# A change to a kernel

A Trainium2 kernel in raw Bass. Each change is traced through the code before it is run; then its result is given, and at the end why.

## The inputs

From the reference program:

~~~python
kernel_name = 'mk_decoder_postln_d2_seqx_r4_bc47c2'
~~~

The reference program's inputs, by name, type and shape:

~~~text
x: float32 [8, 100, 256]
ctx_1024: float32 [8, 361, 256]
mask_Bx1xSxS2_ik1: int32 [8, 1, 100, 361]
L0_attn_Wa_w: float32 [64, 256]
L0_attn_Wa_b: float32 [64]
L0_attn_B_w: float32 [64, 256]
L0_attn_C_w: float32 [256, 64]
L0_attn_D_w: float32 [256, 256]
L0_xattn_Wq: float32 [256, 256]
L0_xattn_bq: float32 [256]
L0_xattn_Wk: float32 [256, 256]
L0_xattn_bk: float32 [256]
L0_xattn_Wv: float32 [256, 256]
L0_xattn_bv: float32 [256]
L0_xattn_Wo: float32 [256, 256]
L0_xattn_bo: float32 [256]
L0_ffn_gate_w: float32 [8, 256]
L0_ffn_expert_w: float32 [8, 256, 256]
L0_ffn_expert_b: float32 [8, 256]
L0_ffn_combine_w: float32 [256, 256]
L1_attn_norm_w: float32 [4, 256]
L1_attn_W_in: float32 [4, 1024, 256]
L1_attn_conv_w: float32 [4, 512, 4]
L1_attn_conv_b: float32 [4, 512]
L1_attn_W_x: float32 [4, 96, 512]
L1_attn_W_dt: float32 [4, 512, 64]
L1_attn_b_dt: float32 [4, 512]
L1_attn_A_log: float32 [4, 512, 16]
L1_attn_D: float32 [4, 512]
L1_attn_W_out: float32 [4, 256, 512]
L1_xattn_Wq: float32 [256, 256]
L1_xattn_bq: float32 [256]
L1_xattn_Wk: float32 [256, 256]
L1_xattn_bk: float32 [256]
L1_xattn_Wv: float32 [256, 256]
L1_xattn_bv: float32 [256]
L1_xattn_Wo: float32 [256, 256]
L1_xattn_bo: float32 [256]
L1_ffn_clip_x: float32 [1]
L1_ffn_clip_down: float32 [1]
L1_ffn_w_gate: float32 [704, 256]
L1_ffn_w_up: float32 [704, 256]
L1_ffn_w_down: float32 [256, 704]
~~~

## The kernel

This version passes the check below. Parts that the changes do not touch are left out, as marked.

~~~python
from contextlib import ExitStack
import concourse.bass as bass
from concourse import mybir
ALU = mybir.AluOpType
ACT = mybir.ActivationFunctionType
F32 = mybir.dt.float32
BF16 = mybir.dt.bfloat16
I32 = mybir.dt.int32
AX = mybir.AxisListType
RMAX = bass.bass_isa.ReduceOp.max
B, S, D = 8, 100, 256
SK = 361
T = B * S
P = 128
KD = D // P
NST = 64
# ... lines 17 to 19 left out
E, TOP = 8, 2
# ... lines 21 to 26 left out
GT = GB * S
I = 704
# ... lines 29 to 36 left out
SET_EXP_TANH = 0
# ... lines 38 to 50 left out
SLOWEST = 1e-27
AT = {
    "K": (0, 1),
    "K1": (6, 7),
    "V0": (2, 3, 4),
# ... lines 56 to 61 stand in the diff
    "N1": 6,
    "N1e": 8,
    "XT": 9,
    "LG": 10,
    "G": 11,
    "E": (10, 11, 12, 13),
# ... lines 68 to 142 left out
        self.eng, self.sem, self.n = eng, sem, 0
# ... lines 144 to 148 left out
class Region:
    def __init__(self, tensor, at=0):
        self.t, self.at = tensor, at
    def take(self, *shape, dtype=F32):
        n = 1
        for s in shape:
            n *= s
        words = n if dtype != BF16 else (n + 1) // 2
        a = self.t[:, self.at:self.at + words]
        self.at += words
        if dtype != F32:
            a = a.bitcast(dtype)
        if len(shape) == 2:
            a = a.rearrange("p (a b) -> p a b", a=shape[0])
        elif len(shape) == 3:
            a = a.rearrange("p (a b c) -> p a b c", a=shape[0], b=shape[1])
        elif len(shape) == 4:
            a = a.rearrange("p (a b c d) -> p a b c d", a=shape[0], b=shape[1], c=shape[2])
        return a
class AttnRows:
# ... lines 169 to 180 left out
    def take_queries(self, region):
        self.x1 = region.take(2, D)
        self.x2T = region.take(2, KD * S)
        self.mk = region.take(2, SK, dtype=I32)
        self.mb = region.take(2, SK + 1, dtype=BF16)
        self.vm = region.take(2, SK)
def decoder(nc, inp, out):
    ctx = ExitStack()
    with ctx:
        def sem(name):
            return ctx.enter_context(nc.semaphore(name))
        def sb(name, shape, dt=F32):
            return ctx.enter_context(nc.sbuf_tensor(name, shape, dt))
        ps = ctx.enter_context(nc.psum_tensor("ps", [P, 8, 512], F32))
        psf = ps[:, :, :].rearrange("p k n -> p (k n)")
        x_tok = sb("x_tok", [S, B, D])
        xm = sb("xm", [S, B, D])
        ident = sb("ident", [P, P])
        identb = sb("identb", [P, P], BF16)
        cst = sb("cst", [P, 4])
        ones_row = sb("ones_row", [1, P])
        wq, wk, wv = (sb(n, [P, KD, D]) for n in ("wq", "wk", "wv"))
        wo = sb("wo", [P, 4, D])
        bq, bk = sb("bq", [P, KD]), sb("bk", [P, KD])
        bvb, bob = sb("bvb", [P, D]), sb("bob", [S, D])
        head8, head_rows = sb("head8", [P, H // KD]), sb("head_rows", [P, 2])
        stat = sb("stat", [P, 4, 24])
        WORDS = 45400
        arena = sb("arena", [P, WORDS])
        front = Region(arena)
        front_rows = AttnRows()
        front_rows.take_inputs(front)
        front_rows.take_scores(front)
        front_rows.take_results(front)
        front_rows.take_queries(front)
        qT_in = front.take(KD, T)
        xT0 = front.take(KD, T)
        hst = front.take(T)
        dec = front.take(T)
        wa, wb = front.take(KD, NST), front.take(KD, NST)
        cw_, dw_ = front.take(D), front.take(KD, D)
# ... lines 222 to 228 stand in the diff
        so = front.take(2, 2 * D)
        mx = front.take(2, D)
        mxT = front.take(2, KD * S)
        ltri = front.take(E, E)
        cmp1, cmp2, probs = front.take(E, E), front.take(E, E), front.take(2, E)
        spread = front.take(P)
# ... lines 235 to 242 left out
        assert front.at <= mam.at
# ... lines 244 to 248 left out
        tail = Region(arena, max(mam.at, front.at))
# ... lines 250 to 271 left out
        wg_q, wu_q = ffn.take(IC, D, dtype=BF16), ffn.take(IC, D, dtype=BF16)
        wd_q = ffn.take(KD, I, dtype=BF16)
        wgT, wuT = ffn.take(KD, I, dtype=BF16), ffn.take(KD, I, dtype=BF16)
        wdT = ffn.take(IC, D, dtype=BF16)
        xT5 = ffn.take(KD, T)
        xqT = ffn.take(KD, T, dtype=BF16)
# ... lines 278 to 280 left out
        hh = ffn.take(IC, T)
        hq = ffn.take(IC, T, dtype=BF16)
        sil = ffn.take(2, GT)
        sdb = ffn.take(D)
        fo = ffn.take(4, D)
# ... lines 286 to 292 stand in the diff
        ab_full, dec_ready, h_ready, y_full, z1_ready, xt_full, xt_ready, xo_ready = (sem(n) for n in (
            "ab_full", "dec_ready", "h_ready", "y_full", "z1_ready", "xt_full", "xt_ready", "xo_ready"))
        z1_out = sem("z1_out")
        hstat = sb("hstat", [P, 2, 5, QUAD])
# ... lines 297 to 303 stand in the diff
            k, r = divmod(g - at, H)
            return (k + 1,) if r == 0 and 0 <= k + 1 < B else ()
        def fin(g, at):
            k, r = divmod(g - at, H)
            return (k - 1,) if r == 0 and 0 <= k - 1 < B else ()
        def keys_at(g, layer):
            for c in range(KD):
                for b in pre(g, AT["K"][c]):
                    if b != 1 or layer == 0:
                        yield b, c
                if layer == 1 and g == AT["K1"][c]:
                    yield 1, c
        def values_at(g, layer):
            for kc in range(KC):
                for b in pre(g, AT["V0"][kc]):
                    if b == 0:
                        yield b, kc
                for b in pre(g, AT["V"][layer][kc]):
# ... lines 322 to 327 left out
        class Attn:
            def __init__(self, layer, rows):
                self.layer = layer
                self.steps = STEPS if layer == 0 else STEPS[H:]
# ... lines 332 to 345 left out
                n = f"a{layer}_"
                self.ctx_in = [sem(n + "ctx_in0"), sem(n + "ctx_in1")]
                self.prod_full = sem(n + "prod_full")
# ... lines 349 to 363 left out
                self.place = {k: n for n, k in enumerate(self.order())}
            def order(self):
                L0 = self.layer == 0
                for g in self.steps:
                    n, i = divmod(g - QUAD, QUAD)
                    if i and has_quad(n):
                        yield n // QUADS, f"T{n % QUADS}{i - 1}"
                    for b, c in keys_at(g, self.layer):
# ... lines 372 to 413 left out
            def wait_full(self, eng, b, name):
                if (b, name) not in self.place:
                    p_full(eng, ROUNDS - 1, "a" + name)
                else:
                    eng.wait_ge(self.prod_full, self.place[b, name] + 1)
            def wait_free(self, eng, b, name):
# ... lines 420 to 423 left out
                if self.layer == 1 and k in (1, 2):
# ... lines 425 to 438 left out
        def load_attn(sp, layer):
            for dst, name in ((wq, "Wq"), (wk, "Wk"), (wv, "Wv"), (wo, "Wo"), (bq, "bq"), (bk, "bk")):
                sp.dma_start(dst[:], inp[f"L{layer}_{name}"]).then_inc(ld_attn, 16)
            sp.dma_start(bvb[:, :], inp[f"L{layer}_bv"].to_broadcast([P, D])).then_inc(ld_attn, 16)
            sp.dma_start(bob[:, :], inp[f"L{layer}_bo"].to_broadcast([S, D])).then_inc(ld_attn, 16)
        def load_ctx(sp, a, b, par):
            if b >= 2:
                a.wait_full(sp, b - 2, "V2")
            sp.dma_start(a.ctxT[:, par], inp["ctxT"][b]).then_inc(a.ctx_in[par], 16)
            if a.layer == 1:
                if b >= 2:
                    sp.wait_ge(a.mask_ready, b - 1)
                sp.dma_start(a.mk[0:S, par], inp["mask"][b]).then_inc(a.ctx_in[par], 16)
# ... lines 452 to 472 left out
        def norm_root(pool, par, many=1):
            G_ = nc.gpsimd
# ... lines 475 to 481 left out
            mark(G_.tensor_scalar(v, var, LN_EPS, 1.0, ALU.add, ALU.mult), 1)
            mark(G_.tensor_tensor(y, v, cst[0:S, 3:4].rearrange("p (o a) -> p o a", o=1).to_broadcast([S, many, 1]),
                                  ALU.pow), 2)
            mark(G_.tensor_tensor(t, y, y, ALU.mult), 3)
            mark(G_.tensor_tensor(t, t, v, ALU.mult), 4)
            mark(G_.tensor_scalar(t, t, -0.5, 1.5, ALU.mult, ALU.add), 5)
            G_.tensor_tensor(y, y, t, ALU.mult).then_inc(n_root, 1)
        def norm_end(dve, par, z, dst, done, again=False):
            norms.ended += not again
            st = stat[0:S, par]
# ... lines 492 to 497 stand in the diff
                name=nc.get_next_instruction_name(), act_func_set_id=which, engine=mybir.EngineType.Activation))
        def mm(outp, lhsT, rhs, first, last):
            return nc.tensor.matmul(outp, lhsT, rhs, start=first, stop=last)
        def pe_k(pe, a, b, par, c):
            if c == 0:
                half = 8 * (a.layer + 1)
# ... lines 504 to 507 left out
            for k in range(KD):
                last = mm(o, wk[:, k, c * P:(c + 1) * P], a.ctxT[:, par, k], k == 0, k == KD - 1)
            last.then_inc(a.made(b, n), 1)
        def pe_v(pe, a, b, par, kc):
            n = f"V{kc}"
            a.wait_free(pe, b, n)
            o = ps[0:rows(kc), a.bank(b, n), 0:D]
            for k in range(KD):
                last = mm(o, a.ctxT[:, par, k, kc * P:kc * P + rows(kc)], wv[:, k, :], k == 0, k == KD - 1)
            last.then_inc(a.made(b, n), 1)
        def pe_q(pe, a, b, par):
# ... lines 519 to 524 stand in the diff
                    last = mm(o, wq[:, k, c * P:(c + 1) * P], rhs, k == 0, k == KD - 1)
                last.then_inc(a.made(b, n), 1)
        def head_of(qd, i):
# ... lines 528 to 533 stand in the diff
                for name in ("K1", "Q0", "Q1"):
                    a.wait_read(pe, b, name)
                if a.layer == 1:
                    pe.wait_ge(a.mask_ready, b + 1)
            if a.layer == 1 and n == 0:
# ... lines 539 to 541 left out
            for i in range(QUAD):
                r = slice(32 * i, 32 * i + 32)
                last = mm(ps[0:S, i, 0:SK], a.qm[r, par, qd], a.kT[r, par, qd // 2], True, a.layer == 0)
            if a.layer == 1:
                for i in range(QUAD):
                    last = mm(ps[0:S, i, 0:SK], identb[0:S, 0:S], a.mb[0:S, par, 0:SK], False, True)
            last.then_inc(a.s_full, 1)
        def pe_probs(pe, a, n, r):
            b, qd = divmod(n, QUADS)
            name = f"T{qd}{r}"
# ... lines 552 to 558 left out
            last.then_inc(a.prod_full, 1)
        def pe_values(pe, a, n):
            b, qd = divmod(n, QUADS)
            for r in range(KC):
                a.wait_read(pe, b, f"T{qd}{r}")
# ... lines 564 to 566 left out
            for kc in range(KC):
                for i in range(QUAD):
                    last = mm(ps[32 * i:32 * i + 32, 4, qd * S:(qd + 1) * S],
# ... lines 570 to 572 left out
        def pe_sums(pe, a, b):
            pe.wait_ge(a.cT_ready, b + 1)
            a.wait_free(pe, b, "SM")
            mm(ps[:, a.bank(b, "SM"), 0:4 * S], spread, a.cT[:, b % 2], True, True).then_inc(a.prod_full, 1)
        def pe_o(pe, a, b, par):
            if a.layer == 0:
# ... lines 579 to 582 left out
            for qd in range(4):
                last = mm(ps[0:S, a.bank(b, "O"), 0:D], a.cT[:, par, qd * S:(qd + 1) * S], wo[:, qd, :], qd == 0, qd == 3)
            last.then_inc(a.prod_full, 1)
# ... lines 586 to 591 left out
        def pe_logits(pe, a, b, par):
            a.wait_read(pe, b, "XT")
            a.wait_free(pe, b, "LG")
            for k in range(KD):
                last = mm(ps[0:S, a.bank(b, "LG"), 0:E], a.x2T[:, par, k * S:(k + 1) * S], gatew[:, k], k == 0, k == KD - 1)
            last.then_inc(a.prod_full, 1)
# ... lines 598 to 609 stand in the diff
            for k in range(KD):
                last = mm(ps[0:S, a.bank(b, "CM"), 0:D], mxT[:, par, k * S:(k + 1) * S], cmw[:, k, :], k == 0, k == KD - 1)
            last.then_inc(a.prod_full, 1)
        def pe_attn(pe, a, steps):
            for g in steps:
                n, i = divmod(g, QUAD)
                if i == 0:
                    if has_quad(n):
                        pe_scores(pe, a, n)
                    if a.layer == 1 and n < 2:
# ... lines 620 to 624 left out
                for b, c in keys_at(g, a.layer):
                    pe_k(pe, a, b, b % 2, c)
                for b, kc in values_at(g, a.layer):
                    pe_v(pe, a, b, b % 2, kc)
                if a.layer == 0:
                    for b in pre(g, AT["Q"]):
# ... lines 631 to 650 left out
                    for j in range(E // 2):
                        for b in fin(g, AT["E"][j]):
# ... lines 653 to 658 left out
                else:
                    for b in pre(g, AT["1XT"]):
                        pe.wait_ge(a.in_ready, b + 1)
                        pe_turn(pe, a, b, "XT", a.x1[0:S, b % 2])
                    for b in pre(g, AT["1Q"]):
                        a.wait_read(pe, b, "XT")
                        pe_q(pe, a, b, b % 2)
                    for b in fin(g, AT["1O"]):
                        pe_o(pe, a, b, b % 2)
                    if g == H * B + 6:
                        pe_ffn_weights(pe)
# ... lines 670 to 675 stand in the diff
                pe.wait_ge(xt_ready, b - 1)
            elif b == 0:
                pe.wait_ge(h_ready, G)
                pe.wait_ge(consts, N_CONST)
            for k in range(KD):
                last = nc.tensor.transpose(ps[:, 2 + b % 2, k * S:(k + 1) * S], x_tok[:, b, k * P:(k + 1) * P],
                                           ident[0:S, 0:S])
            last.then_inc(xt_full, 1)
# ... lines 684 to 696 left out
        def act_probs(act, a, n, r):
            b, qd = divmod(n, QUADS)
            name = f"T{qd}{r}"
# ... lines 700 to 703 left out
        def act_turn(act, a, b, name, dst, scale=1.0):
            a.wait_full(act, b, name)
            nc.scalar.activation(dst, ps[:, a.bank(b, name), 0:KD * S], ACT.Copy, scale=scale).then_inc(a.freed(b, name), 1)
        def act_attn(act, a, steps):
            for g in steps:
# ... lines 709 to 716 left out
                for b, c in keys_at(g, a.layer):
                    act_k(act, a, b, b % 2, c)
                if a.layer == 0:
# ... lines 720 to 733 left out
                    if g == AHEAD["aS"]:
                        table(act, SET_SILU)
                        am_silu(act, 0, 0)
                        table(act, SET_EXP_TANH)
# ... lines 738 to 742 left out
                    if g == AHEAD["aD"]:
                        table(act, SET_SOFTPLUS)
                        am_soft_first(act)
                        table(act, SET_EXP_TANH)
                    for b in fin(g, AT["XT"]):
                        act_turn(act, a, b, "XT", a.x2T[:, b % 2])
                    for b in fin(g, AT["LG"]):
                        st = stat[0:S, b % 2]
                        act.wait_ge(a.lg_ready, b + 1)
                        nc.scalar.activation(probs[0:S, b % 2], ps[0:S, a.bank(b, "LG"), 0:E], ACT.Exp,
                                             bias=st[:, 12:13], scale=1.0,
                                             accum_out=st[:, 13:14]).then_inc(a.freed(b, "LG"), 1)
                    for j in range(E // 2):
                        for b in fin(g, AT["E"][j]):
                            a.wait_full(act, b, f"E{j}")
                            wait(act, a.so_free, b * 4 + j - 1)
                            nc.scalar.activation(so[0:S, j % 2], ps[0:S, a.bank(b, f"E{j}"), :], ACT.Tanh,
# ... lines 760 to 762 left out
                else:
# ... lines 764 to 766 left out
                    for b in pre(g, AT["1XTc"]):
# ... lines 768 to 775 left out
        def act_xt(act, b):
            act.wait_ge(xt_full, b + 1)
            nc.scalar.activation(qT_in[:, :, b * S:(b + 1) * S],
                                 ps[:, 2 + b % 2, 0:KD * S].rearrange("p (k t) -> p k t", k=KD),
                                 ACT.Copy).then_inc(xt_ready, 1)
# ... lines 781 to 787 left out
        def gp_residual(pool, a, b):
            pool.wait_ge(a.in_ready, b + 1)
            nc.gpsimd.tensor_tensor(x_tok[:, b, :], a.x1[0:S, b % 2], bob[:, :], ALU.add).then_inc(xo2, 1)
        def pool_attn(pool, a):
            for g in a.steps:
                n, i = divmod(g, QUAD)
                if a.layer == 1 and i == 0 and has_quad(n - 1):
                    pool_scale(pool, a, n - 1, 2, 2)
# ... lines 796 to 801 stand in the diff
                    if g == AHEAD["gN"]:
                        gm_root_first(pool)
                        gm_rates(pool, 0)
                    if g == AHEAD["gD"]:
                        for c in range(CD):
# ... lines 807 to 810 left out
                else:
                    for b in pre(g, AT["1x"]):
                        norm_root(pool, b % 2)
                    for b in pre(g, AT["1xe"]):
                        gp_residual(pool, a, b)
                    for b in fin(g, AT["1N"]):
# ... lines 817 to 848 stand in the diff
            ffn_pool(pool)
        def dve_v(dve, a, b, par, kc):
            n = f"V{kc}"
            r = rows(kc)
            a.wait_full(dve, b, n)
            if kc == 0:
                wait(dve, a.av_full, (b - 1) * QUADS)
            nc.vector.tensor_tensor(a.vv[0:r, par, kc * H:(kc + 1) * H, 0:DK],
                                    ps[0:r, a.bank(b, n), 0:D].rearrange("p (h d) -> p h d", h=H),
                                    bvb[0:r, :].rearrange("p (h d) -> p h d", h=H), ALU.add).then_inc(a.freed(b, n), 1)
        def dve_q(dve, a, b, par):
            for c in range(KD):
                n = f"Q{c}"
                a.wait_full(dve, b, n)
                nc.vector.scalar_tensor_tensor(
                    a.qm[:, par, 2 * c:2 * c + 2],
                    ps[:, a.bank(b, n), 0:S].rearrange("p (o t) -> p o t", o=1).to_broadcast([P, 2, S]), bq[:, c:c + 1],
                    head_rows[:, :].rearrange("p (h o) -> p h o", o=1).to_broadcast([P, 2, S]), ALU.add,
                    ALU.mult).then_inc(a.freed(b, n), 1)
        def dve_scale(dve, a, n, i, k):
            dve.wait_ge(a.exp_ready, n * QUAD + i + k)
            st = hstat[0:S, n % 2]
            if a.layer == 0:
# ... lines 872 to 895 left out
        def dve_sums(dve, a, b):
            a.wait_full(dve, b, "SM")
            c = a.cT[:, b % 2]
            nc.vector.scalar_tensor_tensor(c, ps[:, a.bank(b, "SM"), 0:4 * S], 2.0, c, ALU.add,
                                           ALU.mult).then_inc(a.freed(b, "SM"), 1)
        def dve_gates(dve, a, b, par):
# ... lines 902 to 906 left out
            pj = pr.rearrange("p (o j) -> p o j", o=1).to_broadcast([S, E, E])
            pe_ = pr.rearrange("p (e o) -> p e o", o=1).to_broadcast([S, E, E])
# ... lines 909 to 911 left out
            step(nc.vector.tensor_tensor(cmp1[0:S], cmp1[0:S], cmp2[0:S], ALU.add))
            step(nc.vector.tensor_reduce(st[:, 16:24], cmp1[0:S], AX.X, ALU.add))
            step(nc.vector.scalar_tensor_tensor(pr, st[:, 16:24], float(TOP), pr, ALU.is_lt, ALU.mult))
        def dve_mix(dve, a, b, par, j):
            m, pr = mx[0:S, par], probs[0:S, par]
            dve.wait_ge(a.th_ready, b * 4 + j + 1)
            nc.vector.scalar_tensor_tensor(so[0:S, j % 2], so[0:S, j % 2], 1.0, ps[0:S, a.bank(b, f"E{j}"), :],
                                           ALU.add, ALU.mult).then_inc(a.freed(b, f"E{j}"), 1)
            a.wait_read(dve, b, f"E{j}")
            for e in (2 * j, 2 * j + 1):
# ... lines 922 to 925 left out
                ins = nc.vector.scalar_tensor_tensor(m, src, pr[:, e:e + 1], m, ALU.mult, ALU.add)
                if e % 2:
                    ins.then_inc(a.so_free, 1)
                    dve.wait_ge(a.so_free, b * 4 + j + 1)
                else:
                    step(ins)
# ... lines 932 to 939 stand in the diff
            norm_start(b % 2, z)
        def query_rows(dve, a, b):
            t = a.x1[0:S, b % 2]
            p_read(dve, ROUNDS - G + b // GB, f"O{b % GB // 2}")
            if b >= 2:
                a.wait_read(dve, b - 2, "XT")
                dve.wait_ge(xo2, b - 1)
            step(nc.vector.tensor_tensor(t, x_tok[:, b, :], xm[:, b, :], ALU.add))
            norm_start(b % 2, t)
        def dve_attn(dve, a, steps):
            V = nc.vector
            for g in steps:
                dve_quad(dve, a, g)
                if a.layer == 1:
                    for b in pre(g, 2):
                        dve_mask(dve, a, b, b % 2)
                for b, kc in values_at(g, a.layer):
                    dve_v(dve, a, b, b % 2, kc)
                if a.layer == 0:
                    for b in pre(g, AT["Qc"]):
# ... lines 960 to 969 left out
                    for b in fin(g, AT["LG"]):
                        a.wait_full(dve, b, "LG")
                        V.tensor_reduce(stat[0:S, b % 2, 12:13], ps[0:S, a.bank(b, "LG"), 0:E], AX.X, ALU.max,
# ... lines 973 to 975 left out
                    for j in range(E // 2):
                        for b in fin(g, AT["M"][j]):
                            dve_mix(dve, a, b, b % 2, j)
                    for b in fin(g, AT["N2"]):
                        z = a.zt[0:S, b % 2]
                        a.wait_full(dve, b, "CM")
                        V.tensor_tensor(z, ps[0:S, a.bank(b, "CM"), 0:D], a.x2[0:S, b % 2],
                                        ALU.add).then_inc(a.freed(b, "CM"), 1)
                        a.wait_read(dve, b, "CM")
                        norm_start(b % 2, z)
                    for b in fin(g, AT["N2e"]):
                        norm_end(dve, b % 2, a.zt[0:S, b % 2], x_tok[:, b, :], a.y_ready)
                        dve.wait_ge(a.y_ready, b + 1)
                        V.tensor_copy(xm[:, b, :], x_tok[:, b, :]).then_inc(a.out_ready, 1)
                else:
                    for b in pre(g, AT["1x"]):
                        query_rows(dve, a, b)
                    for b in pre(g, AT["1xe"]):
# ... lines 994 to 998 left out
                    for b in pre(g, AT["1Qc"]):
# ... lines 1000 to 1006 left out
                    for b in fin(g, AT["1A"]):
# ... lines 1008 to 1010 left out
                        V.tensor_copy(x_tok[:, b, :], a.x2[0:S, b % 2]).then_inc(a.out_ready, 1)
# ... lines 1012 to 1077 left out
        def sp_weights(sp, l):
            sp.dma_start(w_in, inp["w_in"][l]).then_inc(ld_w, 16)
            sp.dma_start(w_x, inp["w_x"][l]).then_inc(ld_w, 16)
            sp.dma_start(w_dt[0:RK, :], inp["w_dt"][l]).then_inc(ld_w, 16)
            sp.dma_start(small, inp["small"][l]).then_inc(ld_w, 16)
            sp.dma_start(dsk[:, l % 2], inp["dsk"][l]).then_inc(ld_w, 16)
        def sp_outputs(sp, l):
            sp.dma_start(w_out, inp["w_out"][l]).then_inc(ld_wo, 16)
# ... lines 1086 to 1129 left out
        def pm_turn(pe, m):
            pe.wait_ge(m_h, m + 1)
            for k in range(KD):
# ... lines 1133 to 1136 left out
                last.then_inc(p_made(m, f"T{k}"), 1)
# ... lines 1138 to 1153 left out
        def pm_dt(pe, m, c):
# ... lines 1155 to 1158 left out
            mm(ps[:, p_bank(m, n), 0:GT], w_dt[0:RK, c * P:(c + 1) * P], dbc[0:RK, :], True, True).then_inc(p_made(m, n), 1)
# ... lines 1160 to 1183 left out
        def guest_pe(pe, u):
            a = attn[1]
            for c in range(KD):
                if u == LAST["pK"][c]:
                    if c == 0:
                        pe.wait_ge(ld_attn, 2 * 16 * N_ATTN)
# ... lines 1190 to 1417 left out
        def gm_rstd(pool, m):
            s = msq[0:S]
            t, r0, tmp = s[:, 12:16], s[:, 8:12], s[:, 16:20]
            pool.wait_ge(m_rs, m + 1)
            nc.gpsimd.tensor_scalar(t, s[:, 0:4], 1.0 / D, LN_EPS, ALU.mult, ALU.add).then_inc(m_rstd, 1)
            nc.gpsimd.tensor_tensor(tmp, r0, r0, ALU.mult).then_inc(m_rstd, 1)
# ... lines 1424 to 1426 left out
            nc.gpsimd.tensor_scalar(tmp, tmp, -0.5, 1.5, ALU.mult, ALU.add).then_inc(m_rstd, 1)
            pool.wait_ge(m_rstd, 5 * m + 4)
            nc.gpsimd.tensor_tensor(nrm4[0:S, :], r0, tmp, ALU.mult).then_inc(m_rstd, 1)
        def gm_root_first(pool):
            s = msq[0:S]
            t, r0, tmp = s[:, 12:16], s[:, 8:12], s[:, 16:20]
            power = cst[0:S, 3:4].to_broadcast([S, GB])
            pool.wait_ge(m_rs, 1)
            nc.gpsimd.tensor_scalar(t, s[:, 0:4], 1.0 / D, LN_EPS, ALU.mult, ALU.add).then_inc(m_root, 1)
            pool.wait_ge(m_root, 1)
            nc.gpsimd.tensor_tensor(r0, t, power, ALU.pow).then_inc(m_root, 1)
            pool.wait_ge(m_root, 2)
            nc.gpsimd.tensor_tensor(tmp, r0, r0, ALU.mult).then_inc(m_root, 1)
# ... lines 1440 to 1442 left out
            nc.gpsimd.tensor_scalar(tmp, tmp, -0.5, 1.5, ALU.mult, ALU.add).then_inc(m_root, 1)
            pool.wait_ge(m_root, 5)
            nc.gpsimd.tensor_tensor(nrm4[0:S, :], r0, tmp, ALU.mult).then_inc(m_rstd, 5)
# ... lines 1446 to 1526 left out
        def vm_unit(dve, unit):
# ... lines 1528 to 1530 left out
            for h in range(2):
# ... lines 1532 to 1536 left out
                if on_dve(unit):
                    nc.vector.tensor_tensor_scan(a, a, bx[:, unit % BX, w], 0.0, ALU.mult, ALU.add).then_inc(m_scan, 1)
# ... lines 1539 to 1541 left out
                else:
                    nc.vector.tensor_tensor_scan(y, a, bx[:, unit % BX, w], 0.0, ALU.mult, ALU.add).then_inc(m_scan, 1)
# ... lines 1544 to 1571 left out
        xo2 = sem("xo2")
        def attn1_sync(sp):
# ... lines 1574 to 1578 left out
            for dst, name in ((wg_f[0:IP], "w_gate"), (wu_f[0:IP], "w_up"), (wd_f, "w_down")):
                sp.dma_start(dst, inp[name]).then_inc(ld_ffn, 16)
            sp.dma_start(clip[:, :], inp["clip"].to_broadcast([P, 2])).then_inc(ld_ffn, 16)
# ... lines 1582 to 1648 left out
        def pe_peak(pe, k):
# ... lines 1650 to 1652 left out
            mm(ps[:, 7, P:P + 1], ones_row[:, :], top[:, k:k + 1], True, True).then_inc(f_amaxed, 1)
# ... lines 1654 to 1691 left out
        def ffn_act(act):
            act.wait_ge(ld_ffn, 16 * 4)
            nc.scalar.activation(clip[:, :], clip[:, :], ACT.Sigmoid).then_inc(f_sig, 1)
# ... lines 1695 to 1720 left out
        def quantise_weight(dve, part):
# ... lines 1722 to 1725 left out
            if part == 0:
                if w == 0:
                    dve.wait_ge(ld_ffn, 16 * 4)
# ... lines 1729 to 1732 left out
            for c in range((part - 1) * n // 2, part * n // 2):
                vstep.mark(V.tensor_scalar(f[:, c], f[:, c], inv[:, c:c + 1], ROUND, ALU.mult, ALU.add))
            h = slice((part - 1) * n // 2, part * n // 2)
            vstep.settle()
            step(V.tensor_scalar(f[:, h], f[:, h], ROUND + QMAX, ROUND - QMAX - 1, ALU.min, ALU.max))
            V.tensor_scalar(q[:, h], f[:, h], -ROUND, None, ALU.add).then_inc(f_wq, 1)
# ... lines 1739 to 1747 left out
        def ffn_dve(dve):
# ... lines 1749 to 1755 left out
            for g in range(G):
                x = xT5[:, :, g * GT:(g + 1) * GT]
                step(V.tensor_scalar(x, x, rx, ROUND, ALU.mult, ALU.add))
# ... lines 1759 to 1774 left out
            for n in range(FU):
                g, c = divmod(n, IC)
                h = hh[0:IP, c, g * GT:(g + 1) * GT]
                V.tensor_scalar(h, h, rhx[0:IP], ROUND, ALU.mult, ALU.add).then_inc(f_r1, 1)
            dve.wait_ge(f_sdb, 1)
            step(V.tensor_scalar(sdb[0:S, :], ps[0:S, 6, 0:D], shx[0:S], None, ALU.mult))
            for b in range(B):
# ... lines 1782 to 1786 left out
                step(V.tensor_tensor(z, z, x_tok[:, b, :], ALU.add))
# ... lines 1788 to 1792 left out
            ffn_out(dve, B - 1)
        def ffn_out(dve, b):
            if b >= 4:
                dve.wait_ge(f_stored[b % 4], 16 * (b // 4))
            norm_end(dve, b % 4, zs[b % 4], fo[0:S, b % 4], f_out, b % 2 == 1)
# ... lines 1798 to 1837 stand in the diff
            pe.wait_ge(ld_attn, 16 * N_ATTN)
            pe_attn(pe, a, EARLY)
# ... lines 1840 to 1846 stand in the diff
            ffn_pe(pe)
# ... lines 1848 to 1854 stand in the diff
                nc.scalar.activation(
# ... lines 1856 to 1868 stand in the diff
            ffn_act(act)
        @block.gpsimd
        def _(pool):
            z = nc.gpsimd.memset
            z(ident[:, :], 0.0).then_inc(pool_steps, 1)
# ... lines 1874 to 1876 left out
            for m in (ident, identb):
                nc.gpsimd.affine_select(out=m[:, :], in_=m[:, :], compare_op=ALU.not_equal, fill=1.0, base=0,
                                        pattern=[[-1, P]], channel_multiplier=1).then_inc(consts, 1)
            nc.gpsimd.affine_select(out=ltri, in_=ltri, compare_op=ALU.is_ge, fill=1.0, base=0,
                                    pattern=[[-1, E], [1, E]], channel_multiplier=0).then_inc(consts, 1)
            z(cst[:, 0:1], LN_EPS).then_inc(consts, 1)
            z(cst[:, 1:2], 1.0).then_inc(consts, 1)
            z(cst[:, 2:3], 1.5).then_inc(consts, 1)
            z(ones_row[:, :], 1.0).then_inc(consts, 1)
            z(dec[0:NST, :], 0.0).then_inc(consts, 1)
            z(front_rows.es[:, :, :], 0.0).then_inc(consts, 1)
            z(front_rows.vv[:, :, :, :], 0.0).then_inc(consts, 1)
            z(head8[:, :], DK ** -0.5).then_inc(consts, 1)
            z(spread, 0.0).then_inc(consts, 1)
            z(cst[:, 3:4], -0.5).then_inc(consts, 1)
            pool.wait_ge(consts, 13)
            z(front_rows.vv[:, :, :, DK:DK + 1], 1.0).then_inc(consts, 1)
            nc.gpsimd.affine_select(out=spread.rearrange("p (i d) -> p i d", i=QUAD),
                                    in_=spread.rearrange("p (i d) -> p i d", i=QUAD),
                                    compare_op=ALU.not_equal, fill=-1.0, base=-DK, pattern=[[-32, QUAD], [0, 32]],
                                    channel_multiplier=1).then_inc(consts, 1)
            nc.gpsimd.affine_select(out=head8[:, :], in_=head8[:, :], compare_op=ALU.is_ge, fill=0.0, base=0,
                                    pattern=[[-DK, H // KD]], channel_multiplier=1).then_inc(consts, 1)
            pool.wait_ge(consts, 16)
            nc.gpsimd.affine_select(out=head8[:, :], in_=head8[:, :], compare_op=ALU.is_ge, fill=0.0,
                                    base=DK - 1, pattern=[[DK, H // KD]], channel_multiplier=-1).then_inc(consts, 1)
            pool_front(pool)
        @block.vector
        def _(dve):
            a = attn[0]
            dve.wait_ge(consts, N_CONST)
            step(nc.vector.tensor_reduce(head_rows[:, :], head8[:, :].rearrange("p (i e) -> p e i", e=2), AX.X, ALU.add))
            for g in range(G):
                dve.wait_ge(dec_ready, g + 1)
# ... lines 1911 to 1922 stand in the diff
                    norm_end(dve, 1 - b % 2, a.zt[0:S, 1 - b % 2], x_tok[:, b - 1, :], z1_out)
# ... lines 1924 to 1930 stand in the diff
            ffn_dve(dve)
def kernel(**inputs):
    import numpy as np
    import concourse.bacc as bacc
# ... lines 1935 to 1941 left out
    def heads_padded(w):
        o = np.zeros((4, 32, 2, 2, D), w.dtype)
        o[:, :DK] = w.reshape(2, 4, 2, DK, D).transpose(1, 3, 0, 2, 4)
        return o.reshape(P, 4, D)
    lay = {
        "xT": chunked(a["x"].reshape(T, D).T),
        "x_tok": a["x"].transpose(1, 0, 2),
        "WaT": chunked(a["L0_attn_Wa_w"].T), "BwT": chunked(a["L0_attn_B_w"].T),
        "Wab": a["L0_attn_Wa_b"].reshape(NST, 1), "CwT": a["L0_attn_C_w"].T, "DwT": chunked(a["L0_attn_D_w"].T),
        "ctxT": a["ctx_1024"].transpose(0, 2, 1).reshape(B, KD, P, SK).transpose(0, 2, 1, 3),
        "mask": a["mask_Bx1xSxS2_ik1"].reshape(B, S, SK),
        "gateT": chunked(a["L0_ffn_gate_w"].T),
        "expT": chunked(a["L0_ffn_expert_w"].reshape(E * D, D).T),
        "exb": a["L0_ffn_expert_b"].reshape(1, E * D),
        "combT": chunked(a["L0_ffn_combine_w"].T),
# ... lines 1957 to 1971 left out
    for n in (0, 1):
        for m in ("Wq", "Wk", "Wv", "Wo"):
            w = a[f"L{n}_xattn_{m}"]
            w = w.T if n == 0 else w
# ... lines 1976 to 1982 left out
    for name, v in lay.items():
        v = np.ascontiguousarray(v)
        arrays[f"in_{name}"] = v
        aps[name] = nc.dram_tensor(f"in_{name}", v.shape, mybir.dt.from_np(v.dtype), kind="ExternalInput").ap()
    out = nc.dram_tensor("out_0", (B, S, D), F32, kind="ExternalOutput").ap()
# ... lines 1988 to 1990 left out
~~~

## The check

Each version is built for the chip and then run in the instruction-level simulator with its race detector on. The run must end, and the outputs must be finite and agree with the reference within bounds. A version can fail by a data race, a semaphore race, a deadlock, NaN or inf, wrong values, a read of memory that it has not written, or a refusal by the build. The simulator fills memory that was never written with NaN and refuses most reads of bytes that still belong to an earlier tile. The race detector takes semaphore waits and drains, with what follows from them, as order. Queue order serves between TensorE's matmuls and transposes, except in the row-tile case below; on another engine it does not order a compute instruction's write after an earlier compute instruction's read, whatever the distance. It also counts as data races, when nothing orders them, two engines on one PSUM bank and 32-partition quadrant, reads included; two matmuls from different row tiles of one tiling mode into one bank and quadrant; and two Pool instructions in which different Q7 cores both read or both write the same 16 partitions, the cores being counted from each operand's start partition. A wait on an engine's compute instruction covers its earlier compute instructions. Most reads of SBUF or PSUM bytes last written under another tensor's name are refused, padding included.

## Change 1, to the kernel above

~~~diff
--- before.py
+++ after.py
@@ -56,6 +56,7 @@
     "V": ((8, 18, 19), (10, 13, 14)),
     "Q": 9,
     "Qc": 9,
+    "xo": 14,
     "C": 4,
     "SM": 5,
     "O": 6,
@@ -222,7 +223,8 @@
         wab = front.take(1)
         gatew = front.take(KD, E)
         exw = front.take(KD, E * D)
-        exb = front.take(E * D)
+        exb = front.take(E * D // P)
+        exp3 = front.take(3, E * D // P, dtype=BF16)
         exb3 = front.take(E * D, dtype=BF16)
         ones3 = front.take(S, dtype=BF16)
         cmw = front.take(KD, D)
@@ -286,7 +288,10 @@
         assert idle.at <= idle_end, (idle.at, idle_end)
         assert ffn.at <= idle_start, (ffn.at, idle_start)
         bc_dram = nc.dram_tensor("bc_scratch", (G, 2, NS, GT), F32)
-        ld_ssm, ld_attn, ld_moe, ld_ffn = (sem(n) for n in ("ld_ssm", "ld_attn", "ld_moe", "ld_ffn"))
+        exb_dram = nc.dram_tensor("exb_scratch", (3, E * D), BF16)
+        ld_attn, ld_moe, ld_ffn = (sem(n) for n in ("ld_attn", "ld_moe", "ld_ffn"))
+        ld_ab, ld_x1, ld_wab, ld_cd, ld_tok = (sem(n) for n in ("ld_ab", "ld_x1", "ld_wab", "ld_cd", "ld_tok"))
+        ld_exb, exb_out, exb_back = sem("ld_exb"), sem("exb_out"), sem("exb_back")
         consts = sem("consts")
         dve_steps, act_steps, pool_steps = sem("dve_steps"), sem("act_steps"), sem("pool_steps")
         n_stat, n_step, n_root = sem("n_stat"), sem("n_step"), sem("n_root")
@@ -297,7 +302,8 @@
         anyv = sb("anyv", [P, 4])
         astep, vstep = Steps(nc.scalar, act_steps), Steps(nc.vector, dve_steps)
         N_CONST = 17
-        N_ATTN, N_MOE = 8, 4
+        N_ATTN, N_MOE = 8, 3
+        YBANK, YBEHIND = (4, 5, 0, 1, 4, 0, 1, 4), (None, None, None, None, 0, 2, 3, 4)
         STEPS = range(-H, H * (B + 1) + 6)
         EARLY, REST = STEPS[:5], STEPS[5:]
         def pre(g, at):
@@ -492,6 +498,7 @@
             dve.wait_ge(n_root, norms.ended)
             nc.vector.tensor_scalar(dst, z, st[:, 6:7], st[:, 9:10], ALU.subtract, ALU.mult).then_inc(done, 1)
         held = sb("held", [1, 1])
+        warm = sb("warm", [1, 1])
         a_bias = sem("a_bias")
         def table(act, which):
             act.add_instruction(mybir.InstLoadActFuncSet(
@@ -519,6 +526,8 @@
             for c in range(KD):
                 n = f"Q{c}"
                 a.wait_free(pe, b, n)
+                if a.layer == 0:
+                    pe.wait_ge(xt_ready, b + 1)
                 o = ps[:, a.bank(b, n), 0:S]
                 for k in range(KD):
                     rhs = (qT_in[:, k, bass.ds(b * S, S)] if a.layer == 0 else a.x2T[:, par, k * S:(k + 1) * S])
@@ -528,6 +537,8 @@
             c, e = divmod(qd, 2)
             return 8 * c + 2 * i + e
         def pe_scores(pe, a, n):
+            if a.layer == 0 and n == 0:
+                pe.wait_ge(xt_ready, B)
             b, qd = divmod(n, QUADS)
             par = b % 2
             if qd == 0:
@@ -598,12 +609,12 @@
         def pe_experts(pe, a, b, par, j):
             n = f"E{j}"
             if b == 0 and j == 0:
-                pe.wait_ge(a_bias, 10)
+                pe.wait_ge(exb_back, 16)
             a.wait_free(pe, b, n)
             o = ps[0:S, a.bank(b, n), :]
             for k in range(KD):
                 mm(o, a.x2T[:, par, k * S:(k + 1) * S], exw[:, k, j * 2 * D:(j + 1) * 2 * D], k == 0, False)
-            mm(o, ones3[0:65, :], exb3[0:65, j * 2 * D:(j + 1) * 2 * D], False, True).then_inc(a.prod_full, 1)
+            mm(o, ones3[0:3, :], exb3[0:3, j * 2 * D:(j + 1) * 2 * D], False, True).then_inc(a.prod_full, 1)
         def pe_combine(pe, a, b, par):
             a.wait_read(pe, b, "MT")
             a.wait_free(pe, b, "CM")
@@ -670,6 +681,11 @@
                     for b in fin(g, AT["1FT"]):
                         pe.wait_ge(a.x_ready, b + 1)
                         pe_turn(pe, a, b, "FT", a.x2[0:S, b % 2])
+        def pe_direct(pe, b):
+            if YBEHIND[b] is not None:
+                pe.wait_ge(z1_ready, YBEHIND[b] + 1)
+            for k in range(KD):
+                mm(ps[0:S, YBANK[b], 0:D], xT0[:, k, b * S:(b + 1) * S], dw_[:, k, :], k == 0, False)
         def pe_xt(pe, b):
             pe.wait_ge(z1_out, b + 1)
             if b >= 2:
@@ -796,6 +812,9 @@
                 if a.layer == 1 and i == 2 and has_quad(n):
                     pool_scale(pool, a, n, 0, 2)
                 if a.layer == 0:
+                    for b in pre(g, AT["xo"]):
+                        pool.wait_ge(xt_full, b + 1)
+                        nc.gpsimd.tensor_tensor(x_tok[:, b, :], x_tok[:, b, :], bob[:, :], ALU.add).then_inc(xo_ready, 1)
                     for at in ("N1", "N2"):
                         for b in fin(g, AT[at]):
                             norm_root(pool, b % 2)
@@ -817,32 +836,24 @@
                         norm_root(pool, b % 2)
         def pool_bias_parts(pool):
             G_ = nc.gpsimd
-            def cast(n, r0, r1):
-                G_.tensor_scalar(exb3[r0:r1, :], exb[r0:r1, :], 1.0, 1.0, ALU.mult, ALU.mult).then_inc(a_bias, 1)
+            def cast(k, n):
+                G_.tensor_scalar(exp3[:, k], exb, 1.0, 1.0, ALU.mult, ALU.mult).then_inc(a_bias, 1)
                 pool.wait_ge(a_bias, n)
-            def left(n, r0, r1):
-                G_.tensor_tensor(exb[r0:r1, :], exb[r0:r1, :], exb3[r0:r1, :], ALU.subtract).then_inc(a_bias, 1)
+            def left(k, n):
+                G_.tensor_tensor(exb, exb, exp3[:, k], ALU.subtract).then_inc(a_bias, 1)
                 pool.wait_ge(a_bias, n)
-            G_.memset(ones3[0:65, :], 0.0).then_inc(a_bias, 1)
-            for k, r in enumerate((0, 32, 64)):
-                pool.wait_ge(a_bias, k + 1)
-                G_.memset(ones3[r:r + 1, :], 1.0).then_inc(a_bias, 1)
-            pool.wait_ge(a_bias, 4)
-            pool.wait_ge(ld_moe, 16 * N_MOE)
-            cast(5, 0, 65)
-            left(6, 0, 65)
-            cast(7, 32, 64)
-            cast(8, 64, 65)
-            left(9, 64, 65)
-            cast(10, 64, 65)
+            pool.wait_ge(ld_exb, 16)
+            cast(0, 1)
+            left(0, 2)
+            cast(1, 3)
+            left(1, 4)
+            cast(2, 5)
+            G_.memset(ones3[0:3, :], 1.0).then_inc(a_bias, 1)
         def pool_front(pool):
+            pool_bias_parts(pool)
             for b in range(B):
                 norm_root(pool, b % 2)
             pool.wait_ge(ld_attn, 16 * N_ATTN)
-            for b in range(B):
-                pool.wait_ge(xt_full, b + 1)
-                nc.gpsimd.tensor_tensor(x_tok[:, b, :], x_tok[:, b, :], bob[:, :], ALU.add).then_inc(xo_ready, 1)
-            pool_bias_parts(pool)
             pool_attn(pool, attn[0])
             mam_pool(pool)
             attn1_pool(pool)
@@ -932,8 +943,7 @@
         def dve_resid(dve, a, b):
             z = a.zt[0:S, b % 2]
             a.wait_full(dve, b, "O")
-            if a.layer == 1:
-                dve.wait_ge(xo2, b + 1)
+            dve.wait_ge(xo2 if a.layer == 1 else xo_ready, b + 1)
             nc.vector.tensor_tensor(z, ps[0:S, a.bank(b, "O"), 0:D], x_tok[:, b, :],
                                     ALU.add).then_inc(a.freed(b, "O"), 1)
             a.wait_read(dve, b, "O")
@@ -1798,40 +1808,48 @@
         block = ctx.enter_context(nc.Block())
         @block.sync
         def _(sp):
-            sp.dma_start(xT0[:, :, :], inp["xT"]).then_inc(ld_ssm, 16)
-            for dst, name in ((wa, "WaT"), (wb, "BwT"), (wab[0:NST, :], "Wab"), (cw_[0:NST, :], "CwT"), (dw_, "DwT")):
-                sp.dma_start(dst, inp[name]).then_inc(ld_ssm, 16)
-            sp.dma_start(x_tok[:, :, :], inp["x_tok"]).then_inc(ld_ssm, 16)
+            sp.dma_start(xT0[:, :, 0:GT], inp["xT"][:, :, 0:GT]).then_inc(ld_ab, 16)
+            sp.dma_start(wa, inp["WaT"]).then_inc(ld_ab, 16)
+            sp.dma_start(wb, inp["BwT"]).then_inc(ld_ab, 16)
+            sp.dma_start(xT0[:, :, GT:T], inp["xT"][:, :, GT:T]).then_inc(ld_x1, 16)
+            sp.dma_start(wab[0:NST, :], inp["Wab"]).then_inc(ld_wab, 16)
+            sp.dma_start(dw_, inp["DwT"]).then_inc(ld_cd, 16)
+            sp.dma_start(cw_[0:NST, :], inp["CwT"]).then_inc(ld_cd, 16)
+            sp.dma_start(x_tok[:, :, :], inp["x_tok"]).then_inc(ld_tok, 16)
+            sp.dma_start(exb, inp["exb"].rearrange("o (p c) -> (o p) c", p=P)).then_inc(ld_exb, 16)
             sp.dma_start(front_rows.ctxT[:, 0], inp["ctxT"][0]).then_inc(attn[0].ctx_in[0], 16)
             load_attn(sp, 0)
             sp.dma_start(gatew, inp["gateT"]).then_inc(ld_moe, 16)
             sp.dma_start(exw, inp["expT"]).then_inc(ld_moe, 16)
-            sp.dma_start(exb[0:65, :], inp["exb"].to_broadcast([65, E * D])).then_inc(ld_moe, 16)
             sp.dma_start(cmw, inp["combT"]).then_inc(ld_moe, 16)
             load_ctx(sp, attn[0], 1, 1)
+            sp.wait_ge(a_bias, 6)
+            sp.dma_start(exb_dram[:, :].rearrange("k (p c) -> p k c", p=P), exp3).then_inc(exb_out, 16)
+            sp.wait_ge(exb_out, 16)
+            sp.dma_start(exb3[0:3, :], exb_dram[:, :]).then_inc(exb_back, 16)
             ctx_rest(sp, attn[0])
             mam_sync(sp)
             attn1_sync(sp)
         @block.tensor
         def _(pe):
-            pe.wait_ge(ld_ssm, 16 * 7)
             for g in range(G):
+                if g == 0:
+                    pe.wait_ge(ld_ab, 16 * 3)
+                else:
+                    pe.wait_ge(ld_x1, 16)
                 t = slice(g * GT, (g + 1) * GT)
                 for j, w in enumerate((wa, wb)):
                     for k in range(KD):
                         last = mm(ps[0:NST, 2 * g + j, 0:GT], w[:, k, :], xT0[:, k, t], k == 0, k == KD - 1)
                 last.then_inc(ab_full, 1)
+            pe.wait_ge(ld_cd, 16 * 2)
+            pe_direct(pe, 0)
+            pe_direct(pe, 1)
             for b in range(B):
-                if b == 0:
-                    pe.wait_ge(h_ready, 1)
-                if b >= 2:
-                    pe.wait_ge(z1_ready, b - 1)
-                t = slice(b * S, (b + 1) * S)
-                o = ps[0:S, b % 2, 0:D]
-                for k in range(KD):
-                    mm(o, xT0[:, k, t], dw_[:, k, :], k == 0, False)
                 pe.wait_ge(h_ready, b // GB + 1)
-                mm(o, hst[0:NST, t], cw_[0:NST, :], False, True).then_inc(y_full, 1)
+                mm(ps[0:S, YBANK[b], 0:D], hst[0:NST, b * S:(b + 1) * S], cw_[0:NST, :], False, True).then_inc(y_full, 1)
+                if b + 2 < B:
+                    pe_direct(pe, b + 2)
                 if b >= 2:
                     pe_xt(pe, b - 2)
             a = attn[0]
@@ -1840,7 +1858,6 @@
             pe_xt(pe, B - 2)
             pe_xt(pe, B - 1)
             pe.wait_ge(ld_moe, 16 * N_MOE)
-            pe.wait_ge(xt_ready, B)
             pe_attn(pe, a, REST)
             mam_pe(pe)
             attn1_pe(pe)
@@ -1848,7 +1865,9 @@
         @block.scalar
         def _(act):
             a = attn[0]
-            act.wait_ge(ld_ssm, 16 * 7)
+            act.wait_ge(consts, 5)
+            nc.scalar.activation(warm[0:1, 0:1], cst[0:1, 1:2], ACT.Sigmoid)
+            act.wait_ge(ld_wab, 16)
             act.wait_ge(consts, N_CONST)
             for g in range(G):
                 act.wait_ge(ab_full, g + 1)
@@ -1856,13 +1875,13 @@
                     dec[0:NST, g * GT:(g + 1) * GT].rearrange("p (b t) -> p b t", b=GB)[:, :, 1:S],
                     ps[0:NST, 2 * g, 0:GT].rearrange("p (b t) -> p b t", b=GB)[:, :, 1:S],
                     ACT.Sigmoid, bias=wab[0:NST, 0:1], scale=1.0).then_inc(dec_ready, 1)
+            table(act, SET_EXP_TANH)
             for b in range(B - 2):
                 act_xt(act, b)
             act.wait_ge(ld_attn, 16 * N_ATTN)
             act_attn(act, a, EARLY)
             for b in range(B - 2, B):
                 act_xt(act, b)
-            table(act, SET_EXP_TANH)
             act_attn(act, a, REST)
             mam_act(act)
             attn1_act(act)
@@ -1911,12 +1930,12 @@
                 t = slice(g * GT, (g + 1) * GT)
                 nc.vector.tensor_tensor_scan(hst[0:NST, t], dec[0:NST, t], ps[0:NST, 2 * g + 1, 0:GT], 0.0,
                                              ALU.mult, ALU.add).then_inc(h_ready, 1)
-            dve.wait_ge(ld_ssm, 16 * 7)
+            dve.wait_ge(ld_tok, 16)
             for b in range(B):
                 z = a.zt[0:S, b % 2]
                 dve.wait_ge(y_full, b + 1)
                 wait(dve, z1_out, b - 1)
-                nc.vector.tensor_tensor(z, ps[0:S, b % 2, 0:D], x_tok[:, b, :], ALU.add).then_inc(z1_ready, 1)
+                nc.vector.tensor_tensor(z, ps[0:S, YBANK[b], 0:D], x_tok[:, b, :], ALU.add).then_inc(z1_ready, 1)
                 dve.wait_ge(z1_ready, b + 1)
                 norm_start(b % 2, z)
                 if b:
@@ -1924,7 +1943,6 @@
             dve.wait_ge(ld_attn, 16 * N_ATTN)
             dve_attn(dve, a, EARLY)
             norm_end(dve, 1, a.zt[0:S, 1], x_tok[:, B - 1, :], z1_out)
-            dve.wait_ge(xo_ready, B)
             dve_attn(dve, a, REST)
             mam_dve(dve)
             attn1_dve(dve)
~~~

### Trace

**Step 1. Hunks in order.**
- `AT["xo"] = 14` is a new Pool step index.
- `exb` shrinks from `take(2048)` to `take(16)`. `exp3 = take(3, 16)` in BF16 is added (24 words).
- DRAM `exb_scratch` (3, 2048) BF16 is added. `ld_ssm` is replaced by `ld_ab`, `ld_x1`, `ld_wab`, `ld_cd`, `ld_tok`; `ld_exb`, `exb_out`, `exb_back` are new.
- `N_MOE` goes from 4 to 3. `YBANK` and `YBEHIND` are added, as is a `warm` tile.
- `pe_q` and `pe_scores` gain `xt_ready` waits.
- `pe_experts` waits on `exb_back` and uses K=3 instead of K=65.
- `pe_direct` is new.
- Pool's `x_tok += bob` moves from `pool_front` into `pool_attn`.
- `pool_bias_parts` is rewritten and now runs first in `pool_front`.
- `dve_resid` waits per b on `xo_ready`.
- SP loads are reordered and split. The PE y loop is pipelined. ACT warms and loads its table earlier. DVE uses `ld_tok` and `YBANK`, and its bulk `xo_ready` wait goes.

**Step 2. Input loads.** B=8, S=100, T=800. `b // GB` and `range(G)` fit GB=4, G=2, GT=400. PE g=0 waits `ld_ab` 48, which is three DMAs at full count. g=1 waits `ld_x1` 16, so all of `xT0` is present before any `pe_direct`. `dw_` and `cw_` are covered by `ld_cd` 32, `wab` by `ld_wab` 16 on ACT, and `x_tok` by `ld_tok` 16 on DVE. Pool and PE touch `x_tok[:, b]` only after `xt_full` or `z1_out`, which follow DVE. `ld_moe` now gets gatew, exw and cmw, 48 = 16*3. Every wait asks for a total, so no partial count is relied on.

**Step 3. Do the y banks collide with sigmoid and scan?** The ab products sit in banks 0 to 3. `pe_direct(0)` and `(1)` use banks 4 and 5, untouched so far. At b=0 PE waits `h_ready` 1, finishes y0, then starts direct(2) in bank 0. ACT read bank 0 before `dec_ready` 1, on which the scan waited; the scan read bank 1 before `h_ready` 1. So direct(2) and direct(3) are ordered.

b=2: direct(4), bank 4, waits `z1_ready` 1, y0 read. b=3: direct(5), bank 0, waits 3, y2 read. b=4: direct(6), bank 1, waits 4, y3 read. b=5: direct(7), bank 4, waits 5, y4 read. Every reuse is behind its reader.

**Step 4. Open groups.** Two groups are open at a time, b+1 and b+2. The bank pairs are (4,5), (5,0), (0,1), (1,4), (4,0), (0,1), (1,4), always distinct. The Trainium skill says a first matmul clears the bits of its own bank only, so no partial sum is lost. `pe_xt` uses banks 2 and 3, after `h_ready` G at b=0.

**Step 5. Can the loop hang?** PE at b=2 needs z1 of 0, which DVE gives after `y_full` 1. PE then needs `z1_out` 1, from norm_end at DVE b=1, which needs y1 and one Pool root. Pool reaches its roots after the bias parts, which need only `ld_exb`. At b=7 `pe_xt(5)` needs `z1_out` 6 and `xt_ready` 4; DVE gives up to 7 inside its loop. The last, 8, comes after DVE's EARLY, whose products PE issues before `pe_xt(7)`. No cycle appears.

**Step 6. Handing the banks to attention.** EARLY covers g=-16 to -12: K0, K1, V0, V1, V2 of b=0. Their `bank()` is left out. Scores take 0 to 3 and values 4, which points to products in 5 to 7. Bank 5 held y1, read before `z1_ready` 5, on which PE waited at b=5. y7 in bank 4 is read before `z1_out` 8, on which `pe_xt(7)` waits before REST. Were an EARLY product in bank 4 it would conflict, but no printed line puts one there.

**Step 7. The moved `xt_ready` wait.** REST starts at g=-11. Q of b=0 is at g=-7 and waits `xt_ready` 1, which covers its slice of `qT_in`; later b wait b+1. Scores n=0 overwrite banks 2 and 3, last read by ACT for xt 6 and 7, and now wait `xt_ready` 8. ACT issues both before its REST, so this is met.

**Step 8. Pool's residual step.** `pre(g, 14)` fires for b=0 at g=-2, b=1 at 14, b=7 at 110. It waits `xt_full` b+1, so the transpose has read `x_tok[:, b]`. `ld_attn` was waited for `bob`. `dve_resid` for b=0 is at g=22 and waits 1; for b=7 at g=134 it waits 8. Pool's root for N1 of b comes at 16b+22, after xo of b at 16b-2, so neither engine blocks the other.

**Step 9. What did the removed DVE wait also cover?** It ordered `zt` writes after norm_end's read. Now resid 0 does `wait_full` O, and PE issues that O after `pe_xt(7)`, which waited `z1_out` 8. That covers both zt halves. What of `bob` being reloaded for layer 1? The guard of that load is left out. DVE's N1e of b=6 at g=120 waits on a Pool root issued after xo 7, before DVE's sums of b=7 at 133, so even a guard on O of b=7 orders the Pool read.

**Step 10. Bias parts.** `exb` [128,16] is loaded from the 2048 values, 16 per partition. cast, left, cast, left, cast raise `a_bias` to 5 with a wait after each, and the memset makes 6. All start at partition 0, so Q7 cores keep their own rows. SP waits 6, writes `exp3` [128,3,16] to "p k c" of the scratch, waits `exb_out` 16, then reads rows 0 to 2 into `exb3`. Layout round-trips: element p*16+c of part k. PE's `exb_back` 16 follows `a_bias` 6, so `ones3[0:3]` is covered too. Three BF16 parts rebuild the bias, as three rows did before. DMA there has no cast.

**Step 11. K=3 after K=128 in one bank.** Are these row tiles of one mode? K=128 spans the array and K=3 sits in row tile 0 of a smaller mode, so the clause on one tiling mode does not apply. The other printed product writers contract over 100 or more rows.

**Step 12. ACT.** `consts` 5 counts two identities, ltri, cst 0, cst 1, so the read of `cst[0:1, 1:2]` is written. `warm` has no reader. EXP_TANH is loaded after both sigmoids; the following copies are filler functions, which the Trainium skill places in every set. Space falls by about 2000 words in `front`.

**Step 13. Weighing.** No printed line gives a fault. The riskiest new access is the bank 4 and 5 use near EARLY and the bank 2/3 scores; `pe.wait_ge(xt_ready, B)` and `YBEHIND` close what is visible. Remaining risk lies in hidden bank choices and hidden users of `ld_ssm`. The forecast is a pass.

Verdict before the run: it passes the check (chance of passing: 79 in 100).

### Result

The version passed the check.

## Why change 1 passed

A near version failed with a data race:

~~~text
PsumBankConflict: PSUM bank conflict (core 0): PE WRITE(ps) and the earlier Activation READ(ps) both use PSUM bank 2, partitions 0-31, and nothing orders them: the earlier instruction is Activation instruction #12 and engine PE is only synchronized with Activation instructions through #11.
Prior Instruction I-5694 : ACT Activation wait:S[xt_full]>=7 out=[dt.float32@arena_set+17374:[[45400, 128], [800, 2], [1, 100]]] in=[dt.float32@ps_set+1024:[[4096, 128], [1, 200]], 0, 1, 0] func=ActivationFunctionType.Copy  update:S[xt_ready]++1
[cut]
~~~

From that version to this one:

~~~diff
--- before.py
+++ after.py
@@ -538,4 +538,6 @@
             return 8 * c + 2 * i + e
         def pe_scores(pe, a, n):
+            if a.layer == 0 and n == 0:
+                pe.wait_ge(xt_ready, B)
             b, qd = divmod(n, QUADS)
             par = b % 2
~~~

The change removes `pe.wait_ge(xt_ready, B)` from before `pe_attn(pe, a, REST)`. Each Q product now waits only for `xt_ready` b+1, and the first of them waits for 1. The risky place is the first group of score matmuls, which write banks 0 to 3, while `act_xt` for b=6 and b=7 reads banks 2 and 3 through `2 + b % 2`. `pe_xt(pe, B - 1)` waits only for `xt_ready` 6, so neither of those reads is covered by it.

The version holds by `if a.layer == 0 and n == 0:` with `pe.wait_ge(xt_ready, B)` in `pe_scores`. The near version lacks exactly these two lines. Its message names an Activation Copy with `wait:S[xt_full]>=7`, which is b=6, reading PSUM bank 2, against a PE write that knows Activation only through #11. The writer's instruction is not named; it is likely the score matmul with i=2. Bank 3 with b=7 would be open in the same way (not run separately).

The rule comes from the check and the message: two engines on one bank and quadrant need an order. The Trainium skill's PSUM page states the same hazard for the chip. In the kernel before the change the bulk wait before REST gave that order. Reuse among the y banks is ordered by `YBEHIND` and its `z1_ready` waits; the first y writes to banks 0 and 1 are ordered by `h_ready`.

The trace in hindsight. The forecast was right. Step 7 decided it: it names banks 2 and 3, the reads for b=6 and b=7, and the wait for 8. Step 11 is false in "The other printed product writers contract over 100 or more rows": the scores contract over 32 rows (`slice(32 * i, 32 * i + 32)`) and the y product over NST = 64. Steps 6, 8 and 9 leaned on left-out lines: `bank()`, the steps at which `dve_resid` and the sums are called, and the guard on reloading `bob`. The pass settles for the simulator that none of these races and that no left-out line still needs `ld_ssm`; it shows nothing for a chip.

To carry over. When a bulk semaphore wait is split into per-item waits, list every bank or buffer the old wait also protected, and check that the first new writer of each waits for its last reader.
